# A change to a kernel

A Trainium2 kernel in raw Bass. Each change is traced through the code before it is run; then its result is given, and at the end why.

## The inputs

From the reference program:

~~~python
kernel_name = 'mk_gps_d1_gnn_r8_c4d255'
~~~

The reference program's inputs, by name, type and shape:

~~~text
x: float32 [6250, 256]
src: int32 [206250]
dst: int32 [206250]
edge_attr_16: float32 [206250, 16]
edge_attr_4: float32 [206250, 4]
L0_gnn_W_n: float32 [256, 256]
L0_gnn_attn_l: float32 [8, 32, 4]
L0_gnn_attn_r: float32 [8, 32, 4]
L0_gnn_attn_m: float32 [8, 16, 4]
L0_mix_Wqkv: float32 [256, 768]
L0_mix_Wout: float32 [256, 256]
L0_mix_gamma: float32 [256]
L0_ffn_Wr: float32 [256, 8]
L0_ffn_br: float32 [8]
L0_ffn_W1: float32 [8, 256, 256]
L0_ffn_b1: float32 [8, 256]
L0_ffn_g1: float32 [8, 256]
L0_ffn_be1: float32 [8, 256]
L0_ffn_m1: float32 [8, 256]
L0_ffn_v1: float32 [8, 256]
L0_ffn_W2: float32 [8, 256, 256]
L0_ffn_b2: float32 [8, 256]
L0_ffn_g2: float32 [8, 256]
L0_ffn_be2: float32 [8, 256]
L0_ffn_m2: float32 [8, 256]
L0_ffn_v2: float32 [8, 256]
L0_ffn_Wo: float32 [8, 256, 256]
L0_ffn_bo: float32 [8, 256]
~~~

## The kernel

This version passes the check below. Parts that the changes do not touch are left out, as marked.

~~~python
from contextlib import ExitStack
import concourse.bass as bass
from concourse import mybir
F32 = mybir.dt.float32
BF16 = mybir.dt.bfloat16
I32 = mybir.dt.int32
U16 = mybir.dt.uint16
F32R = mybir.dt.float32r
ALU = mybir.AluOpType
ACT = mybir.ActivationFunctionType
AX_X = mybir.AxisListType.X
RMAX = bass.bass_isa.ReduceOp.max
P = 128
N = 6250
NT = -(-N // P)
NP = NT * P
LAST = N - (NT - 1) * P
D = 256
# ... lines 19 to 24 left out
E = 206250
C = 8
GE = C * P
G = -(-E // GE)
EP = G * GE
PAD_DST = 8191
V = G + NT - 1
VK = -(-V // P)
VP = VK * P
ROW = D + HT
HW = DH + 1
SUMS = H * HW + H
# ... lines 37 to 44 stand in the diff
THIRD = 1.0 / 3.0
FIRST = 6
LEAD = 5
LN_EPS = 1e-5
BN_EPS = 1e-3
SCALE = DH ** -0.5
X = 8
EL = EP // P
class Kit:
    def __init__(self, nc, ctx):
        self.nc, self.ctx = nc, ctx
    def sb(self, name, shape, dt=F32):
        return self.ctx.enter_context(self.nc.sbuf_tensor(name, shape, dt))
    def ps(self, name, shape, dt=F32):
        return self.ctx.enter_context(self.nc.psum_tensor(name, shape, dt))
    def sem(self, name):
        return self.ctx.enter_context(self.nc.semaphore(name))
def row_of(t, n=1):
    return bass.ds(t, n)
def settle(eng):
    eng.nop(nofuse=True)
def later(t):
    return not (isinstance(t, int) and t < 2)
def tiles(eng, *stages, between=None, unrolled=False):
    def step(t, s):
        for body, lag in stages:
            if isinstance(t, int) and not 0 <= t - lag < NT:
                continue
            body(t - lag, (s + lag) % 2)
    for t in range(5):
        step(t, t % 2)
    if between:
        between()
    if unrolled:
        for t in range(5, NT):
            step(t, t % 2)
    else:
        with eng.Fori(0, (NT - 5) // 2) as k:
            for u in (0, 1):
                step(k * 2 + (5 + u), (5 + u) % 2)
    for t in range(NT, NT + max(lag for _, lag in stages)):
        step(t, t % 2)
def phase_nodes(nc, io, scr):
    with ExitStack() as ctx:
        kit = Kit(nc, ctx)
        sb, ps, sem = kit.sb, kit.ps, kit.sem
        with ExitStack() as early:
            d_em, dn_em, d_lin, dp_lin = (
                early.enter_context(nc.sbuf_tensor(n, [P, EL], I32)) for n in ("d_em", "dn_em", "d_lin", "dp_lin"))
            dm = early.enter_context(nc.sbuf_tensor("dm", [P, EL], F32))
            d16 = early.enter_context(nc.sbuf_tensor("d16", [P, EL], U16))
            pen = early.enter_context(nc.sbuf_tensor("pen", [P, EL], BF16))
            gf, gt, gidx, gb_i = (
                early.enter_context(nc.sbuf_tensor(n, [P, G - 1], I32)) for n in ("gf", "gt", "gidx", "gb_i"))
            gb = early.enter_context(nc.sbuf_tensor("gb", [P, G - 1], F32))
            vcol, quot = (early.enter_context(nc.sbuf_tensor(n, [P, VK], I32)) for n in ("vcol", "quot"))
            vf = early.enter_context(nc.sbuf_tensor("vf", [P, VK], F32))
            cmp = early.enter_context(nc.sbuf_tensor("cmp", [P, VK, G - 1], F32))
            gt_f = early.enter_context(nc.sbuf_tensor("gt_f", [P, 2, VK], F32))
            gt_i, slot = (early.enter_context(nc.sbuf_tensor(n, [P, 2, VK], I32)) for n in ("gt_i", "slot"))
        with ExitStack() as early:
            er3 = early.enter_context(nc.sbuf_tensor("er3", [P, NT, 3 * HT], BF16))
        ktile = sb("ktile", [P, NT, D])
        with ExitStack() as early:
            trow = early.enter_context(nc.sbuf_tensor("trow", [P, 2, ROW], F32))
# ... lines 110 to 117 stand in the diff
        mixo = sb("mixo", [P, 2, D])
        mixf = sb("mixf", [P, 2, D])
        kexp = sb("kexp", [P, 2, D])
        vtile = sb("vtile", [P, NT, D + 1])
        xq = sb("xq", [P, NT, D])
        wqkv = sb("wqkv", [P, KD, 3 * D])
        wout = sb("wout", [P, KD, D])
# ... lines 125 to 127 left out
        st = sb("st", [P, 2, 6])
        mv = sb("mv", [P, 2, 2])
        rstd = sb("rstd", [P, 2, 1])
        er_f = sb("er_f", [P, NT, HT])
        kmax = sb("kmax", [P, D])
        kmaxb = sb("kmaxb", [P, D])
        ctx_sb = sb("ctx_sb", [P, KD, P])
        ctxT = sb("ctxT", [P, KD, P])
        rsum = sb("rsum", [P, KD])
        qmax = sb("qmax", [P, 2, H])
# ... lines 138 to 143 stand in the diff
        ps_qk = [ps(f"ps_qk{i}", [P, 512]) for i in range(2)]
        ps_v = [ps(f"ps_v{i}", [P, 512]) for i in range(2)]
        weights_in = sem("n_weights_in")
        late_in = sem("n_late_in")
        blocks_in = sem("n_blocks_in")
        zeroed = sem("n_zeroed")
        ident_ok = sem("n_ident_ok")
# ... lines 151 to 157 stand in the diff
        rstd_ok = sem("n_rstd_ok")
        xn_ok = sem("n_xn_ok")
        turn_ps = sem("n_turn_ps")
        turn_ok = sem("n_turn_ok")
        proj = sem("n_proj")
        trow_ok = sem("n_trow_ok")
        qkv = sem("n_qkv")
# ... lines 165 to 192 left out
        dst_in = sem("e_dst_in")
        iotas = sem("e_iotas")
        step = sem("e_step")
        derived = sem("e_derived")
        visits_ok = sem("e_visits_ok")
        stored = sem("e_stored")
        STORED = 5 + 5 * VK
        block = ctx.enter_context(nc.Block())
        def flat(t, at):
# ... lines 202 to 218 stand in the diff
            for h in range(H):
                rows = slice(DH * (h % 4), DH * (h % 4) + DH)
# ... lines 221 to 232 stand in the diff
                         io["src"][:, 0:GSLOTS * PRE * C].rearrange("p (i s c) -> p i s c", s=GSLOTS, c=C)
                         [:, :, GSLOTS - 1, :]).then_inc(pidx_in, 16)
            sp.wait_ge(derived, 1)
            sp.dma_start(scr["dm"].rearrange("g p c -> (g p c)").rearrange("(q n) -> q n", q=P),
                         dm[:, :]).then_inc(stored, 16)
            sp.wait_ge(derived, 2)
            sp.dma_start(scr["dst16"].rearrange("(p n) -> p n", p=P), d16[:, :]).then_inc(stored, 16)
# ... lines 240 to 245 stand in the diff
                                  ("visit_tile_f", gt_f[:, 1, k:k + 1]), ("visit_slot", slot[:, 0, k:k + 1]),
# ... lines 247 to 252 stand in the diff
            def reload(t, s):
                if later(t):
                    sp.wait_ge(mixf_ok, t - 1)
                sp.dma_start(xre[:, s, :], io["x"][row_of(t), :, :].rearrange("a p n -> (a p) n")) \
                    .then_inc(xre_in[s], 16)
            def store_mix(t, s):
                sp.wait_ge(mixf_ok, t + 1)
                sp.dma_start(scr["xmix"][row_of(t), :, :].rearrange("a p n -> (a p) n"),
                             mixf[:, s, :]).then_inc(mix_out[s], 16)
            tiles(sp, (reload, 0), (store_mix, 2))
# ... lines 263 to 266 left out
        def _(pool):
# ... lines 268 to 271 left out
            pool.iota(gidx[:, :], pattern=[[1, G - 1]], base=1, channel_multiplier=0).then_inc(iotas, 1)
# ... lines 273 to 280 left out
            def store_table(t, s):
                pool.wait_ge(trow_ok, t * 2 + 1)
                pool.dma_start(scr["table"][row_of(t), :, :].rearrange("a p n -> (a p) n"),
                               trow[:, s, :]).then_inc(table_out[s], 16)
            tiles(pool, (store_table, 0))
# ... lines 286 to 302 left out
            for i in range(PRE_FIRST):
# ... lines 304 to 306 left out
            for i in range(PRE_FIRST, PRE):
                gather_ahead(i)
            store_ahead(PRE - 1)
            pool.wait_ge(ahead_out[0], 16 * ((PRE + 1) // 2))
            pool.wait_ge(ahead_out[1], 16 * (PRE // 2))
        @block.scalar
        def _(act):
# ... lines 314 to 317 left out
            def spread(t, s):
                act.wait_ge(var_ok, t + 1)
                act.activation(rstd[:, s, :], mv[:, s, 1:2], ACT.Sqrt, bias=eps[:, 0:1]).then_inc(std, 1)
# ... lines 321 to 324 left out
            def keep_row(t, s):
                act.wait_ge(proj, t + 1)
                if later(t):
# ... lines 328 to 330 left out
            tiles(act, (spread, 0), (turn, 1), (keep_row, 2))
            act.wait_ge(stored, 16 * STORED)
            act.wait_ge(ident_ok, 2)
            def keep(t, s):
# ... lines 335 to 338 left out
                act.copy(vtile[:, row_of(t), 0:D].rearrange("p a n -> p (a n)"), ps_v[s][:, 0:D]).then_inc(kept, 1)
# ... lines 340 to 343 left out
            tiles(act, (keep, 0), (exp_q, 1))
# ... lines 345 to 347 left out
            tiles(act, (exp_k, 0))
            def turn_q(t, s):
                act.wait_ge(turn_ps, t + (NT + 1))
                if later(t):
                    act.wait_ge(out_mm, t - 1)
                act.copy(qT[:, s, :, :], ps_tr[s][:, :, :]).then_inc(turn_ok, 1)
            def deviate(t, s):
                act.wait_ge(var_ok, t + (NT + 1))
                act.activation(rstd[:, s, :], mv[:, s, 1:2], ACT.Sqrt, bias=eps[:, 0:1]).then_inc(std, 1)
            tiles(act, (turn_q, 0), (deviate, 2))
# ... lines 358 to 365 stand in the diff
            def norm(t, s):
                dve.wait_ge(std, t + 1)
                dve.reciprocal(rstd[:, s, :], rstd[:, s, :]).then_inc(rstd_ok, 1)
# ... lines 369 to 375 stand in the diff
                dve.tensor_tensor(dm[:, :], d_em[:, :], dn_em[:, :], ALU.not_equal).then_inc(derived, 1)
                dve.tensor_copy(d16[:, :], d_lin[:, :]).then_inc(derived, 1)
                dve.wait_ge(derived, 1)
                dve.tensor_tensor(dn_em[:, :], d_lin[:, :], dp_lin[:, :], ALU.not_equal).then_inc(step, 1)
                dve.wait_ge(step, 1)
                dve.tensor_scalar(pen[:, :], dn_em[:, :], NEG, None, ALU.mult).then_inc(derived, 1)
                dve.tensor_single_scalar(gt[:, :], gf[:, :], 7, ALU.arith_shift_right).then_inc(step, 1)
# ... lines 383 to 395 left out
                dve.tensor_copy(gb_i[:, :], gb[:, :]).then_inc(step, 1)
                dve.wait_ge(step, 8 + VK)
                dve.tensor_scalar(quot[:, :], gt_i[:, 0, :], 293, None, ALU.mult).then_inc(step, 1)
                dve.tensor_scalar(slot[:, 1, :], gt_i[:, 0, :], 1, None, ALU.add).then_inc(step, 1)
                dve.wait_ge(step, 10 + VK)
                dve.tensor_single_scalar(quot[:, :], quot[:, :], 11, ALU.arith_shift_right).then_inc(step, 1)
                dve.wait_ge(step, 11 + VK)
# ... lines 403 to 409 stand in the diff
                kk = flat(ktile, t)
                dve.wait_ge(kept, t * 3 + 2)
                if isinstance(t, int) and t == 0:
                    dve.tensor_copy(kmax[:, :], kk).then_inc(kmax_ok, 1)
                else:
                    dve.wait_ge(kmax_ok, t)
                    dve.tensor_tensor(kmax[:, :], kmax[:, :], kk, ALU.max).then_inc(kmax_ok, 1)
                dve.tensor_reduce(qmax[:, s, :], heads(t), AX_X, ALU.max).then_inc(qmax_ok, 1)
                dve.wait_ge(qmax_ok, t + 1)
                dve.tensor_tensor(heads(t), heads(t), qmax[:, s, :].unsqueeze(2).broadcast_to([P, H, DH]),
# ... lines 420 to 426 left out
            tiles(dve, (maxima, 0), (sum_q, 2))
# ... lines 428 to 439 left out
            def shift(t, s):
                if later(t):
                    dve.wait_ge(ctx_mm, t - 1)
                dve.tensor_tensor(kexp[:, s, :], flat(ktile, t), kmaxb[:, :], ALU.subtract).then_inc(ksub, 1)
            def soften(t, s):
                dve.tensor_tensor(heads(t), heads(t), flat(qrs, t).unsqueeze(2).broadcast_to([P, H, DH]),
                                  ALU.mult).then_inc(qsm_ok, 1)
            tiles(dve, (shift, 0), (soften, 1))
# ... lines 448 to 469 left out
            def measure_out(t, s):
                dve.wait_ge(out_mm, t + 1)
                dve.bn_stats(st[:, s, :], ps_v[s][:, 0:D]).then_inc(stats, 1)
                dve.wait_ge(stats, t + (NT + 1))
                settle(dve)
                dve.bn_aggr(mv[:, s, :], st[:, s, :]).then_inc(var_ok, 1)
            def finish(t, s):
                dve.wait_ge(var_ok, t + (NT + 1))
                dve.scalar_tensor_tensor(mixo[:, s, :], ps_v[s][:, 0:D], mv[:, s, 0:1], gamma[:, :],
                                         ALU.subtract, ALU.mult).then_inc(ln_n, 1)
                dve.wait_ge(std, t + (NT + 1))
                dve.reciprocal(rstd[:, s, :], rstd[:, s, :]).then_inc(rstd_ok, 1)
                dve.wait_ge(rstd_ok, t + (NT + 1))
                dve.wait_ge(ln_n, t + 1)
                if later(t):
                    dve.wait_ge(mix_out[s], (t - s) * 8)
# ... lines 486 to 492 stand in the diff
            pe.wait_ge(blocks_in, 16 * 2 * H)
            for k in range(KD):
                for c in range(KD):
                    last = pe.matmul(ps_ft[k][:, 0:2 * HT], wnT[:, c, k * P:k * P + P], bd[:, c, :],
                                     start=(c == 0), stop=(c == KD - 1))
            last.then_inc(attn_w, 1)
            pe.wait_ge(attn_wc, KD)
            pe.wait_ge(ident_ok, 2)
            def turn(t, s):
                pe.wait_ge(xn_ok, t + 1)
                if later(t):
                    pe.wait_ge(turn_ok, t - 1)
                for k in range(KD):
                    last = pe.transpose(ps_tr[s][:, k, :], xn[:, s, k * P:k * P + P], ident[:, :])
                last.then_inc(turn_ps, 1)
            def part(t, at, k):
                return t[:, row_of(at), k * P:k * P + P].rearrange("p a n -> p (a n)")
            def project(t, s):
                pe.wait_ge(turn_ok, t + 1)
                if later(t):
# ... lines 513 to 518 left out
            tiles(pe, (turn, 0), (project, 1), unrolled=True)
            pe.wait_ge(late_in, 16 * 3)
            def project_qkv(t, s):
                if later(t):
# ... lines 523 to 530 left out
            tiles(pe, (project_qkv, 0), unrolled=True)
# ... lines 532 to 555 left out
            def turn_q(t, s):
                pe.wait_ge(qsm_ok, t + 1)
                if later(t):
# ... lines 559 to 563 left out
            def attend(t, s):
                pe.wait_ge(turn_ok, t + (NT + 1))
                if later(t):
# ... lines 567 to 571 left out
            tiles(pe, (turn_q, 0), (attend, 1), unrolled=True)
def phase_edges(nc, io, scr):
    with ExitStack() as ctx:
        kit = Kit(nc, ctx)
        sb, ps, sem = kit.sb, kit.ps, kit.sem
        vg = sb("vg", [1, VP], I32)
        vt = sb("vt", [1, VP], I32)
        vslot = sb("vslot", [1, VP], I32)
        vready = sb("vready", [1, VP], I32)
        gvisit = sb("gvisit", [1, G - 1], I32)
# ... lines 582 to 589 left out
        idx = sb("idx", [P, G * C], I32)
        a4 = sb("a4", [P, SLOTS, 2, C * T])
        a16 = sb("a16", [C * F, SLOTS, 2, P])
        dme = sb("dme", [P, SLOTS, 2, C])
        d16r = sb("d16r", [P, SLOTS, 2, GE], U16)
        penr = sb("penr", [2 * H, SLOTS, GE + 1], BF16)
        er3 = sb("er3e", [P, SLOTS, 2, 3 * HT], BF16)
        gat = sb("gat", [P, GSLOTS, C, ROW])
        ohT = sb("ohT", [P, 2, 2, GE], BF16)
        identb = sb("identb", [P, P], BF16)
        oh = sb("oh", [P, SLOTS, 2, C, P])
# ... lines 601 to 624 left out
        in_ = [sem(f"g_in{i}") for i in range(SLOTS)]
        gathered = [sem(f"g_gathered{i}") for i in range(GSLOTS)]
# ... lines 627 to 653 left out
        block = ctx.enter_context(nc.Block())
        def known(k, low):
            return isinstance(k, int) and k < low
        def pairs(eng, step, after):
            for k in range(LEAD):
                step(k, k % SLOTS)
            with eng.Fori(0, (K - LEAD) // SLOTS - 1) as i:
                for u in range(SLOTS):
                    step(i * SLOTS + (LEAD + u), (LEAD + u) % SLOTS)
            for k in range(K - SLOTS, K + after):
                step(k, k % SLOTS)
        assert (K - LEAD) % SLOTS == 0
# ... lines 666 to 668 left out
        def _(sp):
            sp.dma_start(idx[:, :], io["src"]).then_inc(idx_in, 16)
            sp.dma_start(gvisit[:, :], scr["group_visit"].rearrange("(a n) -> a n", a=1)).then_inc(idx_in, 16)
            for table, name in ((vg, "visit_group"), (vt, "visit_tile"), (vslot, "visit_slot"), (vready, "visit_ready")):
                sp.dma_start(table[:, :], scr[name].rearrange("(a n) -> a n", a=1)).then_inc(tables_in, 16)
            sp.dma_start(tvb[:, 1:VP + 1], scr["visit_tile_f"].rearrange("(a n) -> a n", a=1)
                         .broadcast_to([P, VP])).then_inc(tables_in, 16)
            sp.wait_ge(zeroed, 2)
            for c in range(C):
                sp.dma_start(bdm[F * c:F * c + F, HT * c:HT * c + HT].rearrange("f (h t) -> f h t", h=H),
                             io["attn_m"].rearrange("h f t -> f h t")).then_inc(blocks_in, 16)
            sp.wait_ge(tables_in, 16 * 5)
            def of_visit(table, v, most):
                return sp.value_load(table[0:1, row_of(v)], min_val=0, max_val=most)
            def load(g, t, s, j):
                sp.dma_start(a4[:, s, j, :], io["a4"][row_of(g), :, :].rearrange("a p c -> (a p) c")).then_inc(in_[s], 16)
                sp.dma_start(a16[:, s, j, :], io["a16"][row_of(g), :, :].rearrange("a p c -> (a p) c")).then_inc(in_[s], 16)
                sp.dma_start(dme[:, s, j, :], scr["dm"][row_of(g), :, :].rearrange("a p c -> (a p) c")).then_inc(in_[s], 16)
                sp.dma_start(d16r[:, s, j, :], scr["dst16"].rearrange("(g n) -> g n", n=GE)[row_of(g), :]
                             .broadcast_to([P, GE])).then_inc(in_[s], 16)
                sp.dma_start(penr[H * j:H * j + H, s, :], scr["pen"][row_of(g * GE, GE + 1)].rearrange("(a n) -> a n", a=1)
                             .broadcast_to([H, GE + 1])).then_inc(in_[s], 16)
                sp.dma_start(er3[:, s, j, :], scr["er"][row_of(t), :, :].rearrange("a p c -> (a p) c")).then_inc(in_[s], 16)
            def loads(k, s):
                at = [(of_visit(vg, k * 2 + j, G - 1), of_visit(vt, k * 2 + j, NT - 1)) for j in range(2)]
                if not (isinstance(k, int) and k < SLOTS):
                    sp.wait_ge(mend_ok, k - (SLOTS - 1))
                    sp.wait_ge(z_mm, k - (SLOTS - 1))
                    settle(sp)
                for j in range(2):
                    load(*at[j], s, j)
            def store(w, q, j):
                t = of_visit(vt, w * 2 + j, NT - 1)
                sp.wait_ge(acc_ok, w * 2 + (j + 1))
                settle(sp)
                if j == 1:
                    sp.wait_ge(acc_out[2 * q], (w - q) * 8 + 16)
                elif not known(w, 1):
                    sp.wait_ge(acc_out[2 * (1 - q) + 1], w * 8 + q * 8)
                settle(sp)
                sp.dma_start(scr["acc"][row_of(t), :, :].rearrange("a p c -> (a p) c"),
                             acc[:, 2 * q + j, :]).then_inc(acc_out[2 * q + j], 16)
# ... lines 711 to 723 stand in the diff
        def _(pool):
            pool.memset(bdm[:, :], 0.0).then_inc(zeroed, 1)
            pool.memset(ident[:, :], 0.0).then_inc(zeroed, 1)
            pool.iota(pcol_i[:, :], pattern=[[0, 1]], base=0, channel_multiplier=1).then_inc(pool_ok, 1)
            pool.wait_ge(zeroed, 2)
            pool.affine_select(out=ident[:, :], in_=ident[:, :], compare_op=ALU.not_equal, fill=1.0,
                               base=0, pattern=[[-1, P]], channel_multiplier=1).then_inc(pool_ok, 1)
# ... lines 731 to 734 left out
            def gather(g, c):
                s = g % GSLOTS
# ... lines 737 to 740 left out
            def ahead(g):
                return g % GSLOTS == GSLOTS - 1 and g // GSLOTS < PRE
            def landed(g):
                parts = sum(1 if ahead(f) else C for f in range(g % GSLOTS, g + 1, GSLOTS))
                pool.wait_ge(gathered[g % GSLOTS], 16 * parts)
                pool.nop(nofuse=True).then_inc(ready, 1)
            for g in range(G):
                if g >= GSLOTS:
                    pool.wait_ge(msg_ok, pool.value_load(gvisit[0:1, g - GSLOTS:g - GSLOTS + 1], min_val=1, max_val=V))
                settle(pool)
                if ahead(g):
                    pool.dma_start(gat[:, GSLOTS - 1, :, :].rearrange("p c n -> p (c n)"),
                                   scr["ahead"][g // GSLOTS]).then_inc(gathered[GSLOTS - 1], 16)
# ... lines 754 to 759 left out
            landed(G - 1)
        @block.scalar
        def _(act):
            def heads(t, col):
                return t[:, col:col + HW]
            def one_hot(k, s, j):
                act.wait_ge(oh_ps, k * 2 + (j + 1))
                if not known(k, SLOTS):
                    act.wait_ge(sums, k * 2 - (2 * SLOTS - 2))
                act.copy(oh[:, s, j, :, :], ps_o[:, 0:C, :]).then_inc(oh_ok, 1)
            def take_sums(w, j):
# ... lines 771 to 773 left out
                if not known(w, 1):
# ... lines 775 to 778 left out
            def rescale(w, q, j):
                new, old = 2 * q + j, (2 * q + j + 3) % 4
                if j == 1 or not known(w, 1):
# ... lines 782 to 795 left out
            def step(k, s):
                merging = not known(k, 2)
                more = not (isinstance(k, int) and k + 1 >= K)
                if merging:
                    take_sums(k - 2, 0)
                    take_sums(k - 2, 1)
                if more:
                    one_hot(k + 1, (s + 1) % SLOTS, 0)
                if merging:
                    rescale(k - 2, s % 2, 0)
                if more:
                    one_hot(k + 1, (s + 1) % SLOTS, 1)
                if merging:
                    rescale(k - 2, s % 2, 1)
                if not (isinstance(k, int) and k >= K):
                    weights(k, s)
            pairs(act, step, 2)
        @block.vector
        def _(dve):
# ... lines 815 to 826 left out
            def select(k, s):
                q = s % 2
                dve.wait_ge(in_[s], loaded(k, s))
                if not known(k, 2):
                    dve.wait_ge(oh_ps, k * 2 - 2)
                for j in range(2):
                    dve.tensor_scalar(ohT[:, q, j, :], d16r[:, s, j, :], nodeid[:, row_of(k * 2 + j)], None,
                                      ALU.is_equal).then_inc(ohT_ok, 1)
            def logits(k, s):
                q2 = 2 * C
                dve.wait_ge(z_mm, k + 1)
                dve.tensor_tensor(
                    zm[:, :].rearrange("p (c h t) -> p c h t", c=q2, h=H),
                    ps_z[:, :].rearrange("p (c h t) -> p c h t", c=q2, h=H),
                    a4[:, s, :, :].rearrange("p j (c t) -> p (j c) t", t=T).unsqueeze(2).broadcast_to([P, q2, H, T]),
# ... lines 842 to 856 left out
            def old_maximum(w, q, j, done):
                dve.tensor_scalar(mm[:, j, 0, :], acc[:, (2 * q + j + 3) % 4, H * HW:SUMS], fresh[:, row_of(w * 2 + j)],
# ... lines 859 to 861 left out
            def new_maximum(w, q, j):
                if not known(w, 2):
                    dve.wait_ge(acc_out[2 * q + j], (w - q) * 8)
                dve.tensor_tensor(acc[:, 2 * q + j, H * HW:SUMS], mm[:, j, 0, :], mm[:, j, 1, :],
                                  ALU.max).then_inc(max_ok, 1)
            def below_new_maximum(q, j):
                dve.tensor_tensor(dd[:, j, :, :], mm[:, j, :, :],
                                  acc[:, 2 * q + j, H * HW:SUMS].unsqueeze(1).broadcast_to([P, 2, H]),
                                  ALU.subtract).then_inc(dd_ok, 1)
            def join(w, q, j):
                dve.wait_ge(tmp_ok, w * (2 * H) + (j + 1) * H)
# ... lines 873 to 881 stand in the diff
                                  gat[:, row_of(at), :, 0:D].rearrange("p a c (h d) -> p (a c) h d", h=H),
                                  ps_p.rearrange("p (c j h) -> p c j h", j=2, h=H)[:, :, j, :].unsqueeze(3)
                                  .broadcast_to([P, C, H, DH]),
                                  ALU.mult).then_inc(msg_ok, 1)
            def scans(k, s):
                dve.wait_ge(eT_ps, k + 1)
                dve.tensor_tensor_scan(ps_e[0:2 * H, 0:GE], penr[:, s, 0:GE], ps_e[0:2 * H, 0:GE], NEG,
                                       ALU.add, ALU.max).then_inc(runf_ok, 1)
                if not known(k, 1):
# ... lines 891 to 894 left out
            def differences(k, s):
                q = s % 2
                dve.wait_ge(m_ps, k + 1)
                dve.tensor_tensor(dlt[:, q, :], e[:, :], ps_m[:, 0:2 * C * H], ALU.subtract).then_inc(dlt_ok, 1)
                dve.tensor_tensor(msg[:, 2 * q:2 * q + 2, :, H * HW:SUMS],
                                  ps_m[:, 0:2 * C * H].rearrange("p (c j h) -> p j c h", j=2, h=H),
                                  dme[:, s, :, :].unsqueeze(3).broadcast_to([P, 2, C, H]),
                                  ALU.mult).then_inc(mend_ok, 1)
            select(0, 0)
# ... lines 904 to 911 stand in the diff
                    absent(w, 0, small_a)
                    absent(w, 1, small_b)
# ... lines 914 to 919 stand in the diff
                    group_maximum(0, small_a)
                    group_maximum(1, small_b)
                if alive:
                    leak(k)
                if merging:
                    dve.wait_ge(small_a, w * 3 + 3)
                    new_maximum(w, q, 0)
                    dve.wait_ge(max_ok, w * 2 + 1)
                    old_maximum(w, q, 1, small_b)
                    below_new_maximum(q, 0)
                    dve.wait_ge(small_b, w * 3 + 3)
                    new_maximum(w, q, 1)
# ... lines 932 to 939 stand in the diff
                    dve.wait_ge(runm_ok, k + 1)
                if merging:
                    join(w, q, 0)
                if not (isinstance(k, int) and k + 2 >= K):
# ... lines 944 to 952 stand in the diff
            pe.wait_ge(pool_ok, 3)
            pe.wait_ge(tables_in, 16 * 5)
            def turn_one_hot(k, s, j):
                if j == 1 or not known(k, 1):
                    pe.wait_ge(oh_ok, k * 2 + j)
                settle(pe)
                for c in range(C):
                    last = pe.transpose(ps_o[:, c, :], ohT[:, s % 2, j, c * P:(c + 1) * P], identb[:, :])
                last.then_inc(oh_ps, 1)
            def edge_terms(k, s):
                if not known(k, 1):
# ... lines 964 to 974 left out
            def slots_of(k):
                at = [pe.value_load(vslot[0:1, row_of(k * 2 + j)], min_val=0, max_val=GSLOTS - 1) for j in range(2)]
                return at, pe.value_load(vready[0:1, row_of(k * 2 + 1)], min_val=1, max_val=G)
            def source_terms(at, groups):
                pe.wait_ge(ready, groups)
                for j in range(2):
                    last = pe.matmul(ps_z[:, j * C * HT:(j + 1) * C * HT].rearrange("p (c n) -> p c n", c=C), ident[:, :],
                                     gat[:, row_of(at[j]), :, D:ROW].rearrange("p a c n -> p (a c) n"),
                                     start=False, stop=True, skip_group_check=True)
                last.then_inc(z_mm, 1)
            def turn_logits(k, s):
                pe.wait_ge(e_ok, k * 2 + 2)
                if not known(k, 1):
# ... lines 988 to 991 left out
            def turn_maxima(k, s):
                pe.wait_ge(runm_ok, k + 1)
                if not known(k, 1):
# ... lines 995 to 1001 left out
            def segment_sums(k, s, j, chunks):
                if chunks[0] == 0:
# ... lines 1004 to 1007 left out
                    if not known(k, 1):
# ... lines 1009 to 1019 left out
            source_terms(*slots_of(0))
            def step(k, s):
                alive = not (isinstance(k, int) and k >= K)
                more = not (isinstance(k, int) and k + 1 >= K)
                summing = not known(k, 1) and not (isinstance(k, int) and k > K)
                s1, s0 = (s + 1) % SLOTS, (s - 1) % SLOTS
                if alive:
                    turn_logits(k, s)
                if more:
# ... lines 1029 to 1031 left out
                    edge_terms(k + 1, s1)
                if summing:
                    segment_sums(k - 1, s0, 0, range(C))
                if more:
                    at, groups = slots_of(k + 1)
                    turn_one_hot(k + 1, s1, 1)
                if summing:
# ... lines 1039 to 1048 stand in the diff
    NB = -(-NT // B)
    with ExitStack() as ctx:
        kit = Kit(nc, ctx)
        sb, ps, sem = kit.sb, kit.ps, kit.sem
        w_raw = sb("w_raw", [P, 2, 3, KD, D])
        w_lo = [sb(f"w_lo{i}", [P, X, KD, D], F32R) for i in range(3)]
        w_hi = [sb(f"w_hi{i}", [P, X, KD, D], F32R) for i in range(3)]
# ... lines 1056 to 1067 left out
        st = sb("fst", [P, B, 6])
        mv = sb("fmv", [P, B, 2])
        sd = sb("fsd", [P, B])
        xn = sb("fxn", [P, B, D])
# ... lines 1072 to 1106 left out
        xn_ok = sem("f_xn_ok")
# ... lines 1108 to 1136 left out
        block = ctx.enter_context(nc.Block())
# ... lines 1138 to 1141 left out
        def blocks(eng, prepare, up, middle, down):
            def block_of(b, s, n, following):
                for x in range(X):
# ... lines 1145 to 1151 left out
                    elif not (isinstance(b, int) and b == 0):
# ... lines 1153 to 1168 left out
        def _(sp):
            sp.dma_start(bn[:, :, :], io["bn"].rearrange("p (k n) -> p k n", k=10)).then_inc(bn_in, 16)
            sp.dma_start(wr[:, :, :], io["Wr"].rearrange("(c p) n -> p c n", p=P)).then_inc(weights_in, 16)
            sp.dma_start(brb[:, :], io["br"].rearrange("(a n) -> a n", a=1).broadcast_to([P, X])).then_inc(weights_in, 16)
            sp.dma_start(bo[:, :], io["bo"]).then_inc(weights_in, 16)
            def load(b, n):
                if not (isinstance(b, int) and b == 0):
                    sp.wait_ge(x2_ok, b)
                sp.dma_start(am[:, 0:n, :], scr["acc"][row_of(b * B, n), :, :].rearrange("a p c -> p a c")).then_inc(in_, 16)
                sp.dma_start(xm[:, 0:n, :], scr["xmix"][row_of(b * B, n), :, :].rearrange("a p c -> p a c")).then_inc(in_, 16)
            def load_weights(x):
                if x >= 2:
                    sp.wait_ge(w_parts, 3 * (x - 1))
                for i, name in enumerate(("W1", "W2", "Wo")):
                    sp.dma_start(w_raw[:, x % 2, i, :, :],
                                 io[name][x].rearrange("(c p) n -> p c n", p=P)).then_inc(w_in[x % 2], 16)
# ... lines 1185 to 1194 left out
        def _(pool):
# ... lines 1196 to 1201 left out
            def store(b, s, n):
                pool.wait_ge(y_ok, b * (2 * X) + X * halves(n))
                pool.wait_ge(pool_ok, 3)
                if n == B:
                    pool.dma_start(io["out"][row_of(b * (B * P), B * P), :].rearrange("(a p) c -> p a c", p=P),
                                   y[:, s, :, :]).then_inc(y_out[s], 16)
                else:
                    pool.dma_start(io["out"][N - LAST:N, :], y[0:LAST, s, 0, :]).then_inc(y_out[s], 16)
            for b in range(2):
                store(b, b % 2, B)
            with pool.Fori(0, (FULL - 2) // 2) as k:
                for u in (0, 1):
                    store(k * 2 + (2 + u), u, B)
            store(FULL, 0, NT - FULL * B)
# ... lines 1216 to 1218 left out
        def _(act):
# ... lines 1220 to 1224 left out
            def prepare(b, s, n, x):
                if x == 1:
                    act.wait_ge(mv_ok, b + 1)
                    act.activation(sd[:, 0:n], mv[:, 0:n, 1], ACT.Sqrt, bias=eps[:, 0:1]).then_inc(sd_ok, 1)
# ... lines 1229 to 1239 left out
            def up(b, s, n, x):
                act.wait_ge(h1_ps, b * X + (x + 1))
                if not (isinstance(b, int) and b == 0 and x == 0):
                    act.wait_ge(h1_ok, b * X + x)
                relu(b, n, x, 0, h1, h1_raw)
            def middle(b, s, n, x):
                act.wait_ge(h2_ps, b * X + (x + 1))
                if not (isinstance(b, int) and b == 0 and x == 0):
# ... lines 1248 to 1251 left out
        def _(dve):
# ... lines 1253 to 1274 left out
            def prepare(b, s, n, x):
                heads = am[:, 0:n, 0:H * HW].rearrange("p a (h w) -> p a h w", w=HW)
                if x == 0:
# ... lines 1278 to 1282 left out
                    for a in range(n):
                        dve.tensor_tensor(x2[:, s, a, :].rearrange("p (h d) -> p h d", h=H), heads[:, a, :, 0:DH],
                                          rs[:, a, :].unsqueeze(2).broadcast_to([P, H, DH]), ALU.mult).then_inc(v_ok, 1)
# ... lines 1286 to 1288 left out
                    for a in range(n):
                        dve.bn_stats(st[:, a, :], x2[:, s, a, :]).then_inc(st_ok, 1)
                    dve.wait_ge(st_ok, b * B + n)
                    settle(dve)
                    for a in range(n):
                        last = dve.bn_aggr(mv[:, a, :], st[:, a, :])
                    last.then_inc(mv_ok, 1)
                elif x == 2 and isinstance(b, int) and b == 0:
                    split_weights(0)
                    split_weights(1)
                elif x == 1:
# ... lines 1300 to 1302 left out
                    for a in range(n):
                        dve.tensor_scalar(xn[:, a, :], x2[:, s, a, :], mv[:, a, 0:1], sd[:, a:a + 1],
                                          ALU.subtract, ALU.mult).then_inc(xn_ok, 1)
                elif x == 4:
                    dve.wait_ge(rt_ps, b + 1)
                    dve.tensor_tensor(lo[:, 0:n, :], ps_t[:, 0, 0:n * X].rearrange("p (a x) -> p a x", x=X),
                                      brb[:, :].unsqueeze(1).broadcast_to([P, n, X]), ALU.add).then_inc(lo_ok, 1)
# ... lines 1310 to 1312 left out
                    dve.tensor_tensor(lo[:, 0:n, :], lo[:, 0:n, :], lm[:, 0:n].unsqueeze(2).broadcast_to([P, n, X]),
                                      ALU.subtract).then_inc(ls_ok, 1)
                    split(xnT_hi[:, s, :, 0:n * P], xnT_lo[:, s, :, 0:n * P], xnT[:, :, 0:n * P], xnT_top, b + 1, xnT_parts)
                elif x == 5:
# ... lines 1317 to 1321 left out
                    dve.tensor_tensor(w[:, s, 0:n, :], lo[:, 0:n, :], lm[:, 0:n].unsqueeze(2).broadcast_to([P, n, X]),
# ... lines 1323 to 1326 left out
                elif x == 7:
                    dve.wait_ge(bo_ps, b + 1)
                    if later(b):
                        dve.wait_ge(y_out[s], (b - s) * 8)
                    dve.tensor_tensor(y[:, s, 0:n, :], bo_y[:, 0:n, :], x2[:, s, 0:n, :], ALU.add).then_inc(y0_ok, 1)
            def up(b, s, n, x):
                dve.wait_ge(h1_raw, b * (2 * X) + (2 * x + 2))
                if not (isinstance(b, int) and b == 0 and x < 2):
# ... lines 1335 to 1337 left out
            def middle(b, s, n, x):
                dve.wait_ge(h2_raw, b * (2 * X) + (2 * x + 2))
                if not (isinstance(b, int) and b == 0 and x < 2):
# ... lines 1341 to 1346 left out
                if isinstance(b, int) and b == 0 and x + 2 < X:
# ... lines 1348 to 1361 left out
        def _(pe):
            pe.wait_ge(pool_ok, 3)
            pe.wait_ge(weights_in, 16 * 3)
            def prepare(b, s, n, x):
                if x == 2:
                    pe.wait_ge(xn_ok, b * B + n)
                    if not (isinstance(b, int) and b == 0):
                        pe.wait_ge(y0_ok, b)
                    settle(pe)
                    for k in range(KD):
                        for a in range(n):
                            last = pe.transpose(ps_t[:, k, a * P:(a + 1) * P], xn[:, a, k * P:(k + 1) * P], ident[:, :])
# ... lines 1374 to 1402 left out
            def up(b, s, n, x):
                if isinstance(b, int) and b == 0:
                    pe.wait_ge(w_parts, 3 * x + 1)
                if not (isinstance(b, int) and b == 0 and x == 0):
# ... lines 1407 to 1409 left out
            def middle(b, s, n, x):
                if isinstance(b, int) and b == 0:
                    pe.wait_ge(w_parts, 3 * x + 2)
                pe.wait_ge(h1_ok, b * X + (x + 1))
                if not (isinstance(b, int) and b == 0 and x == 0):
                    pe.wait_ge(h2_raw, b * (2 * X) + 2 * x)
                layer(h2_ps, h1_hi[:, x % 2, :, :], h1_lo[:, x % 2, :, :], 1, x, n)
            def down(b, s, n, x):
                if isinstance(b, int) and b == 0:
                    pe.wait_ge(w_parts, 3 * x + 3)
                pe.wait_ge(h2_ok, b * X + (x + 1))
                for half in range(halves(n)):
                    if x > 0:
                        pe.wait_ge(y_ok, b * (2 * X) + ((x - 1) * halves(n) + half + 1))
                    elif not (isinstance(b, int) and b == 0):
# ... lines 1425 to 1432 left out
INPUTS = {
# ... lines 1434 to 1436 left out
    "src": ((P, G * C), I32), "a4": ((G, P, C * T), F32), "a16": ((G, C * F, P), F32),
    "dst_em": ((EP,), I32), "dst_next_em": ((EP,), I32), "dst_lin": ((EP,), I32),
    "dst_prev_lin": ((EP,), I32), "group_first": ((G - 1,), I32),
# ... lines 1440 to 1442 left out
SCRATCH = {
    "table": ((NT, P, ROW), F32), "er": ((NT, P, 3 * HT), BF16), "xmix": ((NT, P, D), F32),
    "dm": ((G, P, C), F32), "dst16": ((EP,), U16), "pen": ((EP + 1,), BF16),
    "visit_group": ((VP,), I32), "visit_tile": ((VP,), I32), "visit_tile_f": ((VP,), F32),
    "visit_slot": ((VP,), I32), "visit_ready": ((VP,), I32), "group_visit": ((G - 1,), I32),
    "acc": ((NT, P, SUMS), F32), "ahead": ((PRE, P, C * ROW), F32),
}
def build(nc):
    io = {n: nc.dram_tensor(f"in_{n}", s, dt, kind="ExternalInput").ap() for n, (s, dt) in INPUTS.items()}
    io["out"] = nc.dram_tensor("out", (N, D), F32, kind="ExternalOutput").ap()
    scr = {n: nc.dram_tensor(f"scratch_{n}", s, dt).ap() for n, (s, dt) in SCRATCH.items()}
    scr["table_rows"] = scr["table"].rearrange("t p c -> (t p) c")
    phase_nodes(nc, io, scr)
    phase_edges(nc, io, scr)
    phase_ffn(nc, io, scr)
def lay_out(i):
# ... lines 1459 to 1464 left out
    def edge_major(a):
        return a.reshape(G, C, P).transpose(0, 2, 1)
    dst = edges(i["dst"], PAD_DST)
    following = np.full(EP, -1, dst.dtype)
    following[:-1] = dst[1:]
    following[GE - 1::GE] = -1
    before = np.full(EP, -1, dst.dtype)
    before[1:] = dst[:-1]
# ... lines 1473 to 1477 left out
    laid = {
        "x": xp.reshape(NT, P, D), "W_nT": np.asarray(i["L0_gnn_W_n"]).T,
        "src": edges(i["src"]).reshape(G * C, P).T,
        "a4": edges(i["edge_attr_4"]).reshape(G, C, P, T).transpose(0, 2, 1, 3).reshape(G, P, C * T),
        "a16": edges(i["edge_attr_16"]).reshape(G, C, P, F).transpose(0, 1, 3, 2).reshape(G, C * F, P),
        "dst_em": edge_major(dst).reshape(-1), "dst_next_em": edge_major(following).reshape(-1),
        "dst_lin": dst, "dst_prev_lin": before, "group_first": dst[GE::GE], "bn": bn.reshape(P, 10 * X * KD),
# ... lines 1485 to 1499 left out
~~~

## The check

Each version is built for the chip and then run in the instruction-level simulator with its race detector on. The run must end, and the outputs must be finite and agree with the reference within bounds. A version can fail by a data race, a semaphore race, a deadlock, NaN or inf, wrong values, a read of memory that it has not written, or a refusal by the build. The simulator fills memory that was never written with NaN and refuses most reads of bytes that still belong to an earlier tile.

## Change 1, to the kernel above

~~~diff
--- before.py
+++ after.py
@@ -37,8 +37,9 @@
 K = V // 2
 SLOTS = 4
 GSLOTS = 7
-PRE = 25
-PRE_FIRST = 9
+PRE = 24
+PRE_FIRST = 11
+XB = 4
 BEFORE = 5
 NEG = -1.0e30
 SLOPE = 0.2
@@ -110,8 +111,7 @@
             wcat = early.enter_context(nc.sbuf_tensor("wcat", [P, KD, D + 2 * HT], F32))
             wnT = early.enter_context(nc.sbuf_tensor("wnT", [P, KD, D], F32))
             bd = early.enter_context(nc.sbuf_tensor("bd", [P, KD, 2 * HT], F32))
-            xin = early.enter_context(nc.sbuf_tensor("xin", [P, 2, D], F32))
-            xn = early.enter_context(nc.sbuf_tensor("xn", [P, 2, D], F32))
+            xin = early.enter_context(nc.sbuf_tensor("xin", [P, XB, D], F32))
         mixw = sb("mixw", [P, KD, D])
         qT = sb("qT", [P, 2, KD, P])
         xre = sb("xre", [P, 2, D])
@@ -138,6 +138,7 @@
         qsum = sb("qsum", [P, 2, H])
         qrs = sb("qrs", [P, NT, H])
         pidx = sb("pidx", [P, PRE * C], I32)
+        xn = sb("xn", [P, 2, D])
         stage = sb("stage", [P, 2, C, ROW])
         ps_tr = [ps(f"ps_tr{i}", [P, KD, P]) for i in range(2)]
         ps_ft = [ps(f"ps_ft{i}", [P, 512]) for i in range(2)]
@@ -151,7 +152,7 @@
         pool_step = sem("n_pool_step")
         attn_w = sem("n_attn_w")
         attn_wc = sem("n_attn_wc")
-        x_in = [sem(f"n_x_in{i}") for i in range(2)]
+        x_in = [sem(f"n_x_in{i}") for i in range(XB)]
         stats = sem("n_stats")
         var_ok = sem("n_var_ok")
         std = sem("n_std")
@@ -202,17 +203,11 @@
             return t[:, row_of(at), :].rearrange("p a n -> p (a n)")
         @block.sync
         def _(sp):
-            def load_x(t, s):
-                if later(t):
-                    sp.wait_ge(xn_ok, t - 1)
-                sp.dma_start(xin[:, s, :], io["x"][row_of(t), :, :].rearrange("a p n -> (a p) n")) \
-                    .then_inc(x_in[s], 16)
-                if isinstance(t, int) and t == 1:
-                    for dst, name in ((d_em, "dst_em"), (dn_em, "dst_next_em"), (d_lin, "dst_lin"),
-                                      (dp_lin, "dst_prev_lin")):
-                        sp.dma_start(dst[:, :], io[name].rearrange("(p n) -> p n", p=P)).then_inc(dst_in, 16)
-                    sp.dma_start(gf[:, :], io["group_first"].rearrange("(a n) -> a n", a=1).broadcast_to([P, G - 1])) \
-                        .then_inc(dst_in, 16)
+            def load_x(t):
+                if t >= XB:
+                    sp.wait_ge(xn_ok, t - XB + 1)
+                sp.dma_start(xin[:, t % XB, :], io["x"][t]).then_inc(x_in[t % XB], 16)
+            load_x(0)
             sp.dma_start(wnT[:, :, :], io["W_nT"].rearrange("(c p) n -> p c n", p=P)).then_inc(weights_in, 16)
             sp.dma_start(wcat[:, :, 0:D], io["W_n"].rearrange("(c p) n -> p c n", p=P)).then_inc(weights_in, 16)
             sp.wait_ge(zeroed, 1)
@@ -221,12 +216,19 @@
                 for side, name in enumerate(("attn_l", "attn_r")):
                     sp.dma_start(bd[rows, h // 4, HT * side + T * h:HT * side + T * h + T],
                                  io[name][h]).then_inc(blocks_in, 16)
-            tiles(sp, (load_x, 0))
+            for t in range(1, XB):
+                load_x(t)
             late = [
                 (wqkv[:, :, :], io["Wqkv"].rearrange("(c p) n -> p c n", p=P)),
                 (wout[:, :, :], io["Wout"].rearrange("(c p) n -> p c n", p=P)),
                 (gamma[:, :], io["gamma"].rearrange("(a n) -> a n", a=1).broadcast_to([P, D])),
             ]
+            for dst, name in ((d_em, "dst_em"), (dn_em, "dst_next_em"), (d_lin, "dst_lin"), (dp_lin, "dst_prev_lin")):
+                sp.dma_start(dst[:, :], io[name].rearrange("(p n) -> p n", p=P)).then_inc(dst_in, 16)
+            sp.dma_start(gf[:, :], io["group_first"].rearrange("(a n) -> a n", a=1).broadcast_to([P, G - 1])) \
+                .then_inc(dst_in, 16)
+            for t in range(XB, NT // 2):
+                load_x(t)
             for dst, src in late:
                 sp.dma_start(dst, src).then_inc(late_in, 16)
             sp.dma_start(pidx[:, :].rearrange("p (i c) -> p i c", c=C),
@@ -240,6 +242,8 @@
             sp.wait_ge(derived, 3)
             sp.dma_start(scr["pen"][0:EP].rearrange("(p n) -> p n", p=P), pen[:, :]).then_inc(stored, 16)
             sp.dma_start(scr["pen"][EP:EP + 1].rearrange("(p n) -> p n", p=1), pen[0:1, 0:1]).then_inc(stored, 16)
+            for t in range(NT // 2, 3 * NT // 4):
+                load_x(t)
             sp.wait_ge(visits_ok, 1)
             for k in range(VK):
                 for name, src in (("visit_group", gt_i[:, 0, k:k + 1]), ("visit_tile", gt_i[:, 1, k:k + 1]),
@@ -247,6 +251,8 @@
                                   ("visit_ready", slot[:, 1, k:k + 1])):
                     sp.dma_start(scr[name][k * P:(k + 1) * P].rearrange("(p a) -> p a", a=1), src).then_inc(stored, 16)
             sp.dma_start(scr["group_visit"].rearrange("(a n) -> a n", a=1), gb_i[0:1, :]).then_inc(stored, 16)
+            for t in range(3 * NT // 4, NT):
+                load_x(t)
             sp.wait_ge(er_step, 5)
             sp.dma_start(scr["er"].rearrange("t p n -> p t n"), er3[:, :, :]).then_inc(stored, 16)
             sp.wait_ge(kmaxb_ok, 1)
@@ -358,8 +364,8 @@
         @block.vector
         def _(dve):
             def measure(t, s):
-                dve.wait_ge(x_in[s], (t - s) * 8 + 16)
-                dve.bn_stats(st[:, s, :], xin[:, s, :]).then_inc(stats, 1)
+                dve.wait_ge(x_in[t % XB], (t // XB + 1) * 16)
+                dve.bn_stats(st[:, s, :], xin[:, t % XB, :]).then_inc(stats, 1)
                 dve.wait_ge(stats, t + 1)
                 settle(dve)
                 dve.bn_aggr(mv[:, s, :], st[:, s, :]).then_inc(var_ok, 1)
@@ -369,7 +375,7 @@
                 dve.wait_ge(rstd_ok, t + 1)
                 if later(t):
                     dve.wait_ge(turn_ps, t - 1)
-                dve.tensor_scalar(xn[:, s, :], xin[:, s, :], mv[:, s, 0:1], rstd[:, s, 0:1],
+                dve.tensor_scalar(xn[:, s, :], xin[:, t % XB, :], mv[:, s, 0:1], rstd[:, s, 0:1],
                                   ALU.subtract, ALU.mult).then_inc(xn_ok, 1)
             def edge_tables():
                 dve.wait_ge(dst_in, 16 * 5)
@@ -403,7 +409,7 @@
                 dve.tensor_scalar(quot[:, :], quot[:, :], GSLOTS, None, ALU.mult).then_inc(step, 1)
                 dve.wait_ge(step, 12 + VK)
                 dve.tensor_tensor(slot[:, 0, :], gt_i[:, 0, :], quot[:, :], ALU.subtract).then_inc(visits_ok, 1)
-            tiles(dve, (measure, 0), (norm, 1), between=edge_tables)
+            tiles(dve, (measure, 0), (norm, 1), between=edge_tables, unrolled=True)
             def heads(t):
                 return xq[:, row_of(t), :].rearrange("p a (h d) -> p (a h) d", h=H)
             def maxima(t, s):
@@ -486,7 +492,7 @@
                 dve.wait_ge(xre_in[s], (t - s) * 8 + 16)
                 dve.scalar_tensor_tensor(mixf[:, s, :], mixo[:, s, :], rstd[:, s, 0:1], xre[:, s, :],
                                          ALU.mult, ALU.add).then_inc(mixf_ok, 1)
-            tiles(dve, (finish, 1), (measure_out, 0))
+            tiles(dve, (measure_out, 0), (finish, 1))
         @block.tensor
         def _(pe):
             pe.wait_ge(weights_in, 16 * 2)
@@ -711,13 +717,13 @@
             for k in range(SLOTS):
                 loads(k, k)
             def step(k, s):
-                if not known(k, 2):
-                    store(k - 2, s % 2, 0)
+                if not known(k, 3):
+                    store(k - 3, (s + 1) % 2, 1)
                 if not (isinstance(k, int) and k + SLOTS >= K):
                     loads(k + SLOTS, s)
-                if not known(k, 2):
-                    store(k - 2, s % 2, 1)
-            pairs(sp, step, 2)
+                if not (known(k, 2) or isinstance(k, int) and k >= K + 2):
+                    store(k - 2, s % 2, 0)
+            pairs(sp, step, 3)
             for i in range(4):
                 sp.wait_ge(acc_out[i], 16 * len(range(i, V, 4)))
         @block.gpsimd
@@ -873,9 +879,10 @@
                 dve.wait_ge(scaled, w * (2 * H) + (j + 1) * H)
                 dve.tensor_tensor(acc[:, 2 * q + j, 0:H * HW], acc[:, 2 * q + j, 0:H * HW], tmp[:, j, :],
                                   ALU.add).then_inc(acc_ok, 1)
-            def messages(k, s, j):
+            def slot_of(k, j):
+                return dve.value_load(vslot[0:1, row_of(k * 2 + j)], min_val=0, max_val=GSLOTS - 1)
+            def messages(k, s, j, at):
                 b = 2 * (s % 2) + j
-                at = dve.value_load(vslot[0:1, row_of(k * 2 + j)], min_val=0, max_val=GSLOTS - 1)
                 dve.wait_ge(p_ok, k * 2 + 1)
                 m4 = msg[:, b, :, 0:H * HW].rearrange("p c (h w) -> p c h w", w=HW)
                 dve.tensor_tensor(m4[:, :, :, 0:DH],
@@ -904,8 +911,10 @@
             select(1, 1)
             def step(k, s):
                 alive = not (isinstance(k, int) and k >= K)
-                merging = not known(k, 2)
+                merging = not (known(k, 2) or isinstance(k, int) and k >= K + 2)
                 w, q = k - 2, s % 2
+                if not known(k, 1) and not (isinstance(k, int) and k > K):
+                    at = [slot_of(k - 1, j) for j in range(2)]
                 if alive:
                     logits(k, s)
                 if merging:
@@ -914,6 +923,8 @@
                     old_maximum(w, q, 0, small_a)
                 if alive:
                     over_terms(k)
+                if not known(k, 3):
+                    join(k - 3, 1 - q, 1)
                 if merging:
                     dve.wait_ge(small_a, w * 3 + 2)
                     dve.wait_ge(small_b, w * 3 + 1)
@@ -932,8 +943,8 @@
                     dve.wait_ge(max_ok, w * 2 + 2)
                     below_new_maximum(q, 1)
                 if not known(k, 1) and not (isinstance(k, int) and k > K):
-                    messages(k - 1, (s - 1) % SLOTS, 0)
-                    messages(k - 1, (s - 1) % SLOTS, 1)
+                    messages(k - 1, (s - 1) % SLOTS, 0, at[0])
+                    messages(k - 1, (s - 1) % SLOTS, 1, at[1])
                 if alive:
                     scans(k, s)
                 if alive:
@@ -944,9 +955,7 @@
                     select(k + 2, (s + 2) % SLOTS)
                 if alive:
                     differences(k, s)
-                if merging:
-                    join(w, q, 1)
-            pairs(dve, step, 2)
+            pairs(dve, step, 3)
         @block.tensor
         def _(pe):
             pe.wait_ge(blocks_in, 16 * C)
@@ -1039,10 +1048,10 @@
                     segment_sums(k - 1, s0, 1, range(0, BEFORE))
                 if alive:
                     turn_maxima(k, s)
+                if more:
+                    source_terms(at, groups)
                 if summing:
                     segment_sums(k - 1, s0, 1, range(BEFORE, C))
-                if more:
-                    source_terms(at, groups)
             pairs(pe, step, 2)
 def phase_ffn(nc, io, scr):
     B = 4
~~~

### Trace

1. Hunks in order.
   - Constants: `PRE` 25→24, `PRE_FIRST` 9→11, new `XB = 4`.
   - SBUF: `xin` grows to 4 slots; `xn` leaves the early stack and sits before `stage`.
   - Semaphores: `x_in` becomes four.
   - SP, nodes: `load_x` is unrolled and interleaved with late loads, edge-table loads and stores.
   - DVE, nodes: `measure`/`norm` index `t % XB`, with `unrolled=True`; `measure_out` now runs before `finish`.
   - SP, edges: `store(k-3, ..., 1)` first, `store(k-2, ..., 0)` after the loads, `pairs(..., 3)`.
   - DVE, edges: slot loads at the step's head; `join(·,1)` one step later.
   - PE, edges: `source_terms` ahead of the last `segment_sums` chunks.

2. Numbers. NT=49, G=202, V=202+48=250, K=125. H=8, T=4, so HT=32, ROW=288. `pairs` runs k=0..4, the loop covers 5..120, then 121 up to K+after-1.

3. PRE=24. `pidx` takes 7·24·8=1344 columns of the 1616 in `src`. The tail waits become 16·12 and 16·12, which is 12 stores on each parity of 24. `ahead(g)` and the `ahead` scratch shape both follow PRE. The bodies of `gather_ahead` and `store_ahead` are left out; PRE_FIRST only moves the split point of one sequence.

4. Does the new `xin` overlay something live? After `ktile`: trow 2304, wcat 2560, wnT 2048, bd 512, so `xin` is bytes 7424..11520. Old `xin` plus `xn` ended at 11520 as well. The later tenants are mixo 6144..8192, mixf 8192..10240 and kexp 10240..12288. All three are written by DVE after `norm(48)`, and DVE waited on `x_in` for every load before that. `vtile` starts at 12288, so `wqkv`, `wout` and `gamma`, now loaded sooner, lie outside the overlay. `xn` has bytes of its own, and `norm` writes them before `xn_ok` lets PE read.

5. Space. The persistent part is 62464 through kexp, vtile 50372, xq 50176, wqkv and wout 8192, the small tiles with `er_f` and `qrs` about 12000, pidx 768, xn 2048, stage 18432. With about 1.5 KiB assumed for the left-out lines, the total is near 206100, against 208 KiB = 212992 that the Trainium skill's SBUF page calls usable. The change adds 2048-32 bytes. Lines 125 to 127 are left out, so this is not exact, but the room is more than 6 KiB.

6. `load_x` ring. For t≥4 the wait is `xn_ok >= t-3`, so `norm(t-4)`, the last reader of that slot, is done. Tile 4 waits for 1, tile 48 for 45. `measure(t)` waits `(t//4+1)*16`: t=3 needs 16 on sem 3, t=4 needs 32 on sem 0, t=48 needs 208 on sem 0, its 13th load. Can two loads share one semaphore in flight? That would be the case the DMA page warns about; but `xn_ok` at t-3 implies that DVE saw the previous load's full 16. Indexing the Python list `x_in` by `t % XB` needs an int: SP uses Python ranges and DVE is unrolled, so it is one.

7. Can SP block itself? The order is loads 0..3, dst tables, 4..23, late, `derived` 1 to 3, 24..35, `visits_ok`, visit stores, 36..48, `er_step`. DVE runs steps 0..4 on tiles 0..4; load 4 needs only `norm(0)`, which is in step 1. `edge_tables` then needs `dst_in` 80, issued before load 4. So `derived` and `visits_ok` come from DVE work that needs no load behind those waits.
   `stored`: dm, dst16, two pen, group_visit make 5, plus 5·VK, equal to `STORED`; the er store is the 16th, held behind `er_step`. The order among these is unchanged.

8. `measure_out(t)` before `finish(t-1)`. Both `st[s]` and `mv[s]` were last used by tile t-2, whose `finish` ran in step t-1 after waiting on `std`, so ACT's read of `mv` is done. ACT's `deviate(t)` rewrites `rstd[s]` after `var_ok` of t; `bn_aggr(t)` follows `finish(t-2)` on DVE's strict FIFO.
   Deadlock? `measure_out(t)` needs `attend(t)`, which with two `ps_v` buffers needs `finish(t-2)`, in step t-1. That needs `deviate(t-2)` at ACT step t, behind `turn_q(t)`, which needs PE's `turn_q(t)`, issued before `attend(t-1)`. No cycle. The exact wait inside `attend` is left out.

9. SP stores. At k=2, `store(0,0)`. At k=3, `store(0,q=0,1)` waits acc_out[0]≥16, issued a step earlier; then `store(1,q=1,0)` waits acc_out[1]≥16, issued in this step. Parity: (s+1)%2 = (k-3)%2. At k=126, w=123 and w=124. At k=127 only `store(124,0,1)`. The final counts 63, 63, 62, 62 match.
   Loads now stand ahead of `store(k-2,0)`: `loads(k+4)` waits `mend_ok` k+1, from DVE step k. DVE's `new_maximum` in step k needs the stores of w=k-4: j=0 from SP step k-2, j=1 from SP step k-1. Neither waits on DVE step k.

10. `join(k-3, 1-q, 1)`. The acc_ok sequence remains (w,0),(w,1): `join(k-3,1)` comes before `join(k-2,0)` in step k. It waits `scaled` and `tmp_ok` from ACT step k-1, whose `rescale(k-3,1)` depends on `join(k-3,0)` of DVE step k-1.
    Is something overwritten meanwhile? `old_maximum(w,q,0)` writes `mm` and reads only columns H*HW:SUMS, which the join does not write. `below_new_maximum`, which rewrites `dd`, stays after the join and its wait on ACT. If `take_sums(k-2,1)` waits for this join to free `tmp`, DVE reaches the join needing only ACT step k-1 and PE step k-1 from what is printed. `over_terms` is left out.
    At k=127: alive and merging are false, q=1, so the call is join(124,0,1), right in parity.

11. Slot loads. `at` is set for 1≤k≤125, exactly where `messages` runs. Has `vslot` landed? DVE step 0 waited for `z_mm` 1, and PE reached that after `tables_in` 80. The registers are loaded and used within one step.

12. `source_terms(k+1)` ahead of the last three chunks. It writes `ps_z` with `start=False`, so it clears no has_written bits, and `edge_terms(k+1)` already claimed `ps_z` earlier in the step. Could `ready` now hang PE? `segment_sums(k-1,1,range(0,BEFORE))` has already consumed both message halves, so nothing Pool needs from DVE is delayed behind it.
    Who relied on `z_mm` k+2 meaning that all of `segment_sums(k-1)` was done? `differences(k+1)` rewrites that `msg` parity, but waits `m_ps` k+2 from PE step k+1; the tensor page states that matmuls complete in program order. `absent(k-1)` in DVE step k+1 probably reads the sums in PSUM; its lines (842 to 856) are left out, and a wait on `sums` there cannot be seen. ACT's one_hot carries such a wait explicitly.

13. Weighing. No printed line gives a fault: counts, parities, tails and overlays all agree. The riskiest new access is DVE's read of the segment sums now that `z_mm` fires before the last chunks, with its wait unseen; for `msg` the line `dve.wait_ge(m_ps, k + 1)` closes it. The riskiest rewritten buffer, `xin`, is closed by `sp.wait_ge(xn_ok, t - XB + 1)`. The forecast is a pass; if it fails, a data race on those sums is likeliest.

Verdict before the run: it passes the check (chance of passing: 79 in 100).

### Result

The version passed the check. It also gave the right result on a Trainium2 chip.

## Why change 1 passed

A near version read memory that it had not written, or went out of bounds:

~~~text
RuntimeError: Attempt to read data for sbuf tensor vtile (id: 39) accessed memory that's potentially conflicting with
  - xn (line 115, 
~~~

From that version to this one:

~~~diff
--- before.py
+++ after.py
@@ -113,5 +113,4 @@
             bd = early.enter_context(nc.sbuf_tensor("bd", [P, KD, 2 * HT], F32))
             xin = early.enter_context(nc.sbuf_tensor("xin", [P, XB, D], F32))
-            xn = early.enter_context(nc.sbuf_tensor("xn", [P, 2, D], F32))
         mixw = sb("mixw", [P, KD, D])
         qT = sb("qT", [P, 2, KD, P])
@@ -140,4 +139,5 @@
         qrs = sb("qrs", [P, NT, H])
         pidx = sb("pidx", [P, PRE * C], I32)
+        xn = sb("xn", [P, 2, D])
         stage = sb("stage", [P, 2, C, ROW])
         ps_tr = [ps(f"ps_tr{i}", [P, KD, P]) for i in range(2)]
@@ -720,8 +720,8 @@
                 if not known(k, 3):
                     store(k - 3, (s + 1) % 2, 1)
+                if not (isinstance(k, int) and k + SLOTS >= K):
+                    loads(k + SLOTS, s)
                 if not (known(k, 2) or isinstance(k, int) and k >= K + 2):
                     store(k - 2, s % 2, 0)
-                if not (isinstance(k, int) and k + SLOTS >= K):
-                    loads(k + SLOTS, s)
             pairs(sp, step, 3)
             for i in range(4):
~~~

The tightest place is the overlay of early buffers on later ones. In the code's allocation order the early group after `ktile` takes `trow` 2304, `wcat` 2560, `wnT` 2048 and `bd` 512 bytes, 7424 in all; `xin` with `XB = 4` adds 4096 and ends at 11520. The persistent buffers from `mixw` to `kexp` take six times 2048, so `vtile` starts at 12288. The early group stops 768 bytes short of it, exactly where the passing kernel's two-slot `xin` plus `xn` stopped.

The near version kept `xn` in the early group. It then spans 11520 to 13568 and covers the first 1280 bytes of `vtile`: all of tile 0's 1028-byte row and part of tile 1's. The message names exactly that pair: a read of `vtile` that found bytes of `xn`. Likely part of `vtile` is filled early, before `norm` writes `xn`, and is not refilled; that write is in left-out lines. The line `xn = sb("xn", [P, 2, D])` gives `xn` bytes of its own and so prevents this. The rule, that a read must not meet another buffer's data, comes from the check and the message. The near version's other difference, the place of `loads` beside `store`, has no tie to the message.

The trace in hindsight. Step 4 decided it: it added the early group to 11520, placed `vtile` at 12288 and saw that `xn` "has bytes of its own". It did not work out that `xn` left in the early group would end at 13568, inside `vtile`; step 13 ranked the segment sums and `xin` as riskier. Step 3 misstates one count, without effect on the forecast: `pidx` takes 24·8 = 192 columns, picked out of the first 1344 of `src`, as the 768 bytes in step 5 imply. Step 12 says too much with "consumed both message halves": chunks 5 to 7 of the second half are still unread when `source_terms(k + 1)` runs. The other steps are not shown false. Step 5 assumed 1.5 KiB for unseen lines, and the build confirms that the space suffices. Steps 8, 10 and 12 rested in part on left-out lines: the waits in `attend`, `over_terms`, and the wait on `sums` around `absent`. The pass, with the race detector on, settles those doubts for the simulator; the chip gave the right result too.

To carry over. When a buffer in a released allocation group grows, add up that group's end in bytes against the start of each later buffer laid over it, and check whether any of those is written before the early group's last write or read. Here moving one 2048-byte buffer out kept the old end.
